# A change to a kernel

A Trainium2 kernel in Tile for eight cores. Each change is traced through the code before it is run; then its result is given, and at the end why.

## The inputs

From the reference program:

~~~python
kernel_name = 'mk_seq_postln_d1_jaxref_r4_d1227e'
~~~

The reference program's inputs, by name, type and shape, before any split over the cores:

~~~text
L0_attn_x: bfloat16 [4, 512, 512]
L0_attn_Wq: bfloat16 [512, 2048]
L0_attn_Wk: bfloat16 [512, 2048]
L0_attn_Wv: bfloat16 [512, 2048]
L0_attn_Wproj: bfloat16 [2048, 512]
L0_attn_q_rms_w: bfloat16 [128]
L0_attn_k_rms_w: bfloat16 [128]
L0_attn_subln_w: bfloat16 [128]
L0_ffn_w_router: bfloat16 [512, 8]
L0_ffn_w_fc: bfloat16 [8, 512, 512]
L0_ffn_w_proj: bfloat16 [8, 512, 512]
~~~

## The kernel

This version passes the check below.

~~~python
import math
import numpy as np
import concourse.bass as bass
from concourse import mybir
BF = mybir.dt.bfloat16
F32 = mybir.dt.float32
I32 = mybir.dt.int32
AF = mybir.ActivationFunctionType
ALU = mybir.AluOpType
AX = mybir.AxisListType
EPS = 1e-5
D = 128
NH = 8
NE = 8
SAFE_W = 34.0 / math.sqrt(D)
def input_shard_spec():
    return {
        "L0_attn_x": (("core_a", "core_b"), None, None),
        "L0_attn_Wq": (None, "hbm"),
        "L0_attn_Wk": (None, "hbm"),
        "L0_attn_Wv": (None, "hbm"),
        "L0_attn_Wproj": ("hbm", None),
    }
def _slope(h):
    return 2.0 ** (-0.5 * (h + 1))
def _groups(slot):
    if slot < 2:
        return [(j, j + 1, 128 * j + 64) for j in range(4)]
    return [(0, 2, 128), (2, 4, 384)]
def _bias_columns():
    cols = {}
    for h in range(4):
        for i in range(4):
            for (j0, j1, ref) in _groups(h):
                if j1 > i:
                    cols.setdefault((h, 128 * i - ref), len(cols))
    return cols
BCOLS = _bias_columns()
NB = len(BCOLS)
def _tables():
    import ml_dtypes
    p = np.arange(128, dtype=np.float64)
    t = np.zeros((8, 128, NB + 16 + 8), np.float32)
    for r in range(8):
        for (h, delta), c in BCOLS.items():
            t[r, :, c] = _slope(h + 8 * (r % 2)) * (p + delta)
        for i in range(4):
            for h in range(4, 8):
                f = np.exp(_slope(h + 8 * (r % 2)) * (p + 128 * i - 256)).astype(np.float32)
                t[r, :, NB + 4 * i + h - 4] = f.astype(ml_dtypes.bfloat16).astype(np.float32)
        for h in range(8):
            t[r, :, NB + 16 + h] = _slope(h + 8 * (r % 2))
    return t
def _const_matrices():
    c = np.zeros((128, 4, 128), np.float32)
    c[:, 0] = np.eye(128)
    for R in range(8):
        for q in range(16):
            for j in range(2):
                c[R * 16 + q, 1 + j, j * 64 + (R // 2) * 16 + q] = 1.0
    c[:, 3] = 1.0
    return c
def kernel(tc, ins, outs):
    nc = tc.nc
    import ml_dtypes
    x, Wq, Wk, Wv, Wp = (ins["L0_attn_" + n] for n in ("x", "Wq", "Wk", "Wv", "Wproj"))
    out = outs[0]
    nc.scalar.preload_act_table_set("natural_log_exp_and_others")
    pid = nc.sync.partition_id()
    cmat_d = nc.inline_tensor(_const_matrices().astype(ml_dtypes.bfloat16), name="cmat_d")
    tab_d = nc.inline_tensor(_tables(), name="tab_d")
    groups = [list(range(8))]
    with (
        tc.sbuf_pool(name="const", bufs=1) as cp,
        tc.sbuf_pool(name="wts", bufs=1) as wp,
        tc.sbuf_pool(name="work", bufs=2) as sp,
        tc.sbuf_pool(name="small", bufs=4) as sm,
        tc.psum_pool(name="ps", bufs=2) as ps,
    ):
        cm = cp.tile([128, 4, 128], BF, name="cm")
        xs = cp.tile([128, 4, 512], BF, name="xs")
        wqs = wp.tile([128, 4, 1024], BF, name="wqs")
        wks = wp.tile([128, 4, 1024], BF, name="wks")
        wvs = wp.tile([128, 4, 1024], BF, name="wvs")
        wps = wp.tile([128, 8, 512], BF, name="wps")
        rw = cp.tile([128, 3], BF, name="rw")
        rwb = cp.tile([128, 2, 128], BF, name="rwb")
        tab = cp.tile([128, NB + 24], F32, name="tab")
        xr = x[0].rearrange("(a p) c -> p a c", p=128)
        for i, n in enumerate(("q_rms_w", "k_rms_w")):
            nc.scalar.dma_start(out=rwb[:, i, :], in_=ins["L0_attn_" + n].rearrange("(o p) -> o p", o=1).broadcast_to([128, 128]))
        nc.sync.dma_start(out=xs[:, 0:2], in_=xr[:, 0:2])
        nc.scalar.dma_start(out=cm[:], in_=cmat_d[:])
        for i, n in enumerate(("q_rms_w", "k_rms_w", "subln_w")):
            nc.scalar.dma_start(out=rw[:, i : i + 1], in_=ins["L0_attn_" + n].rearrange("(p o) -> p o", o=1))
        def load(t, w, c0, c1):
            nc.sync.dma_start(out=t[:, :, c0:c1], in_=w.rearrange("(a p) c -> p a c", p=128)[:, :, c0:c1])
        load(wqs, Wq, 0, 256)
        load(wks, Wk, 0, 256)
        load(wvs, Wv, 0, 512)
        nc.sync.dma_start(out=tab[:], in_=tab_d[bass.ds(pid, 1)].rearrange("o p c -> (o p) c"))
        load(wqs, Wq, 256, 512)
        load(wks, Wk, 256, 512)
        load(wvs, Wv, 512, 1024)
        nc.sync.dma_start(out=xs[:, 2:4], in_=xr[:, 2:4])
        load(wqs, Wq, 512, 1024)
        load(wks, Wk, 512, 1024)
        nc.sync.dma_start(out=wps[:], in_=Wp.rearrange("(h p) c -> p h c", p=128))
        wr = cp.tile([128, 4, 8], BF, name="wr")
        nc.sync.dma_start(out=wr[:], in_=ins["L0_ffn_w_router"].rearrange("(a p) e -> p a e", p=128))
        wfc, wpj = [], []
        for e in range(NE):
            f = wp.tile([128, 4, 512], BF, name=f"wfc{e}")
            nc.sync.dma_start(out=f[:], in_=ins["L0_ffn_w_fc"][e].rearrange("(a p) d -> p a d", p=128))
            g = wp.tile([128, 4, 512], BF, name=f"wpj{e}")
            nc.sync.dma_start(out=g[:], in_=ins["L0_ffn_w_proj"][e].rearrange("(a p) d -> p a d", p=128))
            wfc.append(f)
            wpj.append(g)
        ident, msel, ones = cm[:, 0], (cm[:, 1], cm[:, 2]), cm[:, 3]
        wab = cp.tile([128, 128], F32, name="wab")
        nc.vector.tensor_mul(wab[:], rwb[:, 0], rwb[:, 1])
        wmx = cp.tile([128, 2], F32, name="wmx")
        nc.vector.tensor_reduce(wmx[:, 0:1], wab[:], AX.X, ALU.max, apply_absolute_value=True)
        safe = cp.tile([128, 1], F32, name="safe")
        nc.vector.tensor_scalar(safe[:], wmx[:, 0:1], SAFE_W, None, ALU.is_le)
        unsafe = cp.tile([1, 1], I32, name="unsafe")
        nc.vector.tensor_scalar(unsafe[:], wmx[0:1, 0:1], SAFE_W, None, ALU.is_gt)
        wqk0 = cp.tile([128, 1], F32, name="wqk0")
        nc.vector.scalar_tensor_tensor(wqk0[:], rw[:, 0:1], 1.0 / math.sqrt(D), rw[:, 1:2], ALU.mult, ALU.mult)
        wqk = cp.tile([128, 1], F32, name="wqk")
        nc.vector.tensor_mul(wqk[:], wqk0[:], safe[:])
        subw = cp.tile([128, 1], F32, name="subw")
        nc.vector.tensor_mul(subw[:], rw[:, 2:3], safe[:])
        iota8 = cp.tile([128, 8], F32, name="iota8")
        nc.gpsimd.iota(iota8[:], pattern=[[1, 8]], base=0, channel_multiplier=0, allow_small_or_imprecise_dtypes=True)
        xT = [cp.tile([128, 4, 256], BF, name=f"xT{p}") for p in range(2)]
        def xtrans(p):
            for cc_ in range(2):
                tp = ps.tile([128, 2, 2, 128], BF, name="tp", tag="S")
                for c in range(2):
                    for o in range(2):
                        nc.tensor.transpose(tp[:, c, o, :], xs[:, 2 * p + o, (2 * cc_ + c) * 128 : (2 * cc_ + c) * 128 + 128], ident)
                (nc.vector.tensor_copy if cc_ else nc.scalar.copy)(xT[p][:, 2 * cc_ : 2 * cc_ + 2, :], tp.rearrange("p c o t -> p c (o t)"))
        vx = cp.tile([128, 4, NH, 129], BF, name="vx")
        nc.gpsimd.memset(vx[:, :, 0:4, 128:129], 1.0)
        vfac = tab[:, NB : NB + 16].rearrange("p (i h) -> p i h", i=4)
        nc.gpsimd.tensor_copy(vx[:, :, 4:8, 128], vfac)
        khT = [cp.tile([128, 2, 512], BF, name=f"kh{u}") for u in range(4)]
        rkk = [cp.tile([128, 2, 4], F32, name=f"rk{u}") for u in range(4)]
        yT = [[cp.tile([128, 2, 256], BF, name=f"yT{p}{u}") for u in range(4)] for p in range(2)]
        everys = [cp.tile([128, 8, 512], BF, name=f"every{pc}") for pc in range(2)]
        st = {}
        def Q(n):
            p, u = divmod(n, 4)
            qp = ps.tile([128, 2, 256], F32, name="qp", tag="q", bufs=1)
            for o in range(2):
                for k in range(4):
                    nc.tensor.matmul(qp[:, o], wqs[:, k, (2 * u + o) * 128 : (2 * u + o) * 128 + 128], xT[p][:, k, :], start=k == 0, stop=k == 3)
            q2 = sp.tile([128, 2, 256], BF, name="q2")
            nc.scalar.activation(q2[:], qp[:], AF.Square)
            st["q", n] = qp, q2
        def K(n):
            p, u = divmod(n, 4)
            ts = slice(256 * p, 256 * p + 256)
            kp = ps.tile([128, 2, 256], F32, name="kp", tag="kv")
            for o in range(2):
                for k in range(4):
                    nc.tensor.matmul(kp[:, o], wks[:, k, (2 * u + o) * 128 : (2 * u + o) * 128 + 128], xT[p][:, k, :], start=k == 0, stop=k == 3)
            kh = khT[u][:, :, ts]
            (nc.vector.tensor_copy if p else nc.scalar.copy)(kh, kp[:])
            k2 = sp.tile([128, 2, 256], BF, name="k2")
            nc.vector.tensor_mul(k2[:], kh, kh)
            st["k", n] = k2
        def SS(n):
            qp, q2 = st.pop(("q", n))
            ss = ps.tile([128, 2, 256], F32, name="ss", tag="ss", bufs=1)
            nc.tensor.matmul(ss[:], ones, q2[:], start=True, stop=True)
            lq = sp.tile([128, 2, 256], F32, name="lq")
            nc.scalar.activation(lq[:], ss[:], AF.Ln, bias=EPS, scale=1.0 / D)
            rq = sp.tile([128, 2, 256], F32, name="rq")
            nc.scalar.activation(rq[:], lq[:], AF.Exp, scale=-0.5)
            qh = sp.tile([128, 2, 256], BF, name="qh")
            nc.vector.scalar_tensor_tensor(qh[:], qp[:], wqk[:], rq[:], ALU.mult, ALU.mult)
            st["qh", n] = qh
        def KS(n):
            p, u = divmod(n, 4)
            k2 = st.pop(("k", n))
            ks = ps.tile([128, 2, 2], F32, name="ks", tag="misc", bufs=1)
            for o in range(2):
                for i in range(2):
                    nc.tensor.matmul(ks[:, o, i : i + 1], k2[:, o, i * 128 : i * 128 + 128], ones[:, 0:1], start=True, stop=True)
            lk = sm.tile([128, 2, 2], F32, name="lk")
            nc.scalar.activation(lk[:], ks[:], AF.Ln, bias=EPS, scale=1.0 / D)
            nc.scalar.activation(rkk[u][:, :, 2 * p : 2 * p + 2], lk[:], AF.Exp, scale=-0.5)
        def V(p, g, o):
            i = 2 * p + o
            vp = ps.tile([128, 4, 128], F32, name="vp", tag="kv")
            for k in range(4):
                nc.tensor.matmul(vp[:], xT[p][:, k, o * 128 : o * 128 + 128], wvs[:, k, g * 512 : g * 512 + 512], start=k == 0, stop=k == 3)
            if g == 0:
                nc.vector.tensor_copy(vx[:, i, 0:4, 0:128], vp[:])
            else:
                nc.vector.tensor_tensor(vx[:, i, 4:8, 0:128], vp[:], vfac[:, i].unsqueeze(2).broadcast_to([128, 4, 128]), ALU.mult)
        def S(n, o, b):
            p, u = divmod(n, 4)
            h, qh = 2 * u + o, st["qh", n]
            sps = ps.tile([128, 2, 256], F32, name="sps", tag="S")
            pt = sp.tile([128, 2, 256], BF, name=f"pt{b}")
            diag = b == p
            for ii in range(2):
                i, f = 2 * b + ii, ii if diag else 0
                nc.tensor.matmul(sps[:, ii, 0 : 256 - 128 * f], khT[u][:, o, i * 128 : i * 128 + 128], qh[:, o, 128 * f : 256], start=True, stop=True)
            for ii in range(2):
                i, f = 2 * b + ii, ii if diag else 0
                w = 256 - 128 * f
                rk = rkk[u][:, o, i : i + 1]
                if h >= 4:
                    nc.scalar.activation(pt[:, ii, 0:w], sps[:, ii, 0:w], AF.Exp, scale=rk)
                else:
                    for (j0, j1, ref) in _groups(h):
                        a, e = max(j0, i, 2 * p), min(j1, 2 * p + 2)
                        if a >= e:
                            continue
                        col = BCOLS[(h, 128 * i - ref)]
                        sl = slice(128 * (a - 2 * p - f), 128 * (e - 2 * p - f))
                        nc.scalar.activation(pt[:, ii, sl], sps[:, ii, sl], AF.Exp, bias=tab[:, col : col + 1], scale=rk)
            if diag:
                nc.gpsimd.affine_select(out=pt[:, :, 0:128], in_=pt[:, :, 0:128], pattern=[[0, 2], [1, 128]], compare_op=ALU.is_ge, fill=0.0, base=0, channel_multiplier=-1)
            st["pt", n, o, b] = pt
        def PV(n, o):
            p, u = divmod(n, 4)
            h = 2 * u + o
            if o == 0:
                st["y1", n] = sp.tile([128, 2, 2, 128], BF, name="y1"), sm.tile([128, 4], F32, name="sq")
            y1, sq = st["y1", n]
            yp = ps.tile([128, 2, 129], F32, name="yp", tag="y", bufs=1)
            for jo in range(2):
                j = 2 * p + jo
                for i in range(j + 1):
                    f = i % 2 if i // 2 == p else 0
                    c0 = 128 * (jo - f)
                    nc.tensor.matmul(yp[:, jo, :], st["pt", n, o, i // 2][:, i % 2, c0 : c0 + 128], vx[:, i, h, :], start=i == 0, stop=i == j)
            rl = sm.tile([128, 2], F32, name="rl")
            nc.vector.reciprocal(rl[:], yp[:, :, 128])
            nc.vector.tensor_tensor(y1[:, o], yp[:, :, 0:128], rl[:].unsqueeze(2).broadcast_to([128, 2, 128]), ALU.mult)
            for jo in range(2):
                junk = sp.tile([128, 128], BF, name="junk")
                c = 2 * o + jo
                nc.vector.tensor_tensor_reduce(junk[:], y1[:, o, jo], y1[:, o, jo], 1.0, 0.0, ALU.mult, ALU.add, sq[:, c : c + 1])
        def N(n):
            y1, sq = st.pop(("y1", n))
            ly = sm.tile([128, 4], F32, name="ly")
            nc.scalar.activation(ly[:], sq[:], AF.Ln, bias=EPS, scale=1.0 / D)
            ry = sm.tile([128, 4], F32, name="ry")
            nc.scalar.activation(ry[:], ly[:], AF.Exp, scale=-0.5)
            yn = sp.tile([128, 4, 128], BF, name="yn")
            nc.gpsimd.tensor_tensor(yn[:], y1.rearrange("p o j d -> p (o j) d"), ry[:].unsqueeze(2).broadcast_to([128, 4, 128]), ALU.mult)
            st["yn", n] = yn
        def T(n):
            p, u = divmod(n, 4)
            yn = st.pop(("yn", n))
            tp = ps.tile([128, 512], BF, name="tp", tag="misc", bufs=1)
            for c in range(4):
                nc.tensor.transpose(tp[:, c * 128 : c * 128 + 128], yn[:, c, :], ident)
            nc.vector.tensor_scalar(yT[p][u].rearrange("p o t -> p (o t)"), tp[:], subw[:], None, ALU.mult)
        parts = [cp.tile([128, 2, 512], BF, name=f"part{pc}") for pc in range(2)]
        recvs = [cp.tile([128, 2, 512], BF, name=f"recv{pc}") for pc in range(2)]
        def PJ(pc, o):
            pp = ps.tile([128, 512], F32, name="pp", tag="kv")
            for h in range(NH):
                nc.tensor.matmul(pp[:], yT[pc][h // 2][:, h % 2, o * 128 : o * 128 + 128], wps[:, h, :], start=h == 0, stop=h == NH - 1)
            nc.vector.scalar_tensor_tensor(parts[pc][:, o, :], xs[:, 2 * pc + o, :], 0.5, pp[:], ALU.mult, ALU.add)
        def exchange(pc, between):
            recv = recvs[pc]
            with tc.collective(replica_groups=groups, shared_outs=[recv[:]], sems=1) as cc:
                inc = cc.remote_dma_broadcast_einops(recv[:], parts[pc][:], remote_sem=cc.sems[0], rearrange="R (S q) a f -> S (R q) a f")
                between()
                cc.wait_inc(cc.sems[0], inc, acquire=[recv[:]])
        x1f, wtok, x1Ts = {}, {}, {}
        def R1(pc):
            recv = recvs[pc]
            xp = ps.tile([128, 512], F32, name="xp", tag="y", bufs=1)
            for j in range(2):
                nc.tensor.matmul(xp[:], msel[j], recv[:, j, :], start=j == 0, stop=j == 1)
            x1 = cp.tile([128, 512], F32, name=f"x1_{pc}")
            x1b = sp.tile([128, 512], BF, name="x1b")
            layernorm(nc, sm, xp, [(nc.vector, x1b[:]), (nc.vector, x1[:])])
            x1f[pc] = x1
            st["x1b", pc] = x1b
        def R2(pc):
            x1b = st.pop(("x1b", pc))
            tp = ps.tile([128, 512], BF, name="tp", tag="misc", bufs=1)
            for c in range(4):
                nc.tensor.transpose(tp[:, c * 128 : c * 128 + 128], x1b[:, c * 128 : c * 128 + 128], ident)
            x1T = cp.tile([128, 4, 128], BF, name=f"x1T{pc}")
            nc.scalar.copy(x1T[:], tp.rearrange("p (c t) -> p c t", c=4))
            x1Ts[pc] = x1T
        def R3(pc):
            x1T = x1Ts[pc]
            lg = ps.tile([128, 8], F32, name="lg", tag="misc", bufs=1)
            for k in range(4):
                nc.tensor.matmul(lg[:], x1T[:, k], wr[:, k, :], start=k == 0, stop=k == 3)
            lgs = sm.tile([128, 8], F32, name="lgs")
            nc.vector.tensor_copy(lgs[:], lg[:])
            mx = sm.tile([128, 8], F32, name="mx")
            ix = sm.tile([128, 8], mybir.dt.uint32, name="ix")
            nc.vector.max_with_indices(mx[:], ix[:], lgs[:])
            ixf = sm.tile([128, 2], F32, name="ixf")
            nc.vector.tensor_copy(ixf[:], ix[:, 0:2])
            ed = sm.tile([128, 1], F32, name="ed")
            nc.vector.tensor_sub(ed[:], mx[:, 1:2], mx[:, 0:1])
            nc.scalar.activation(ed[:], ed[:], AF.Exp)
            p1 = sm.tile([128, 2], F32, name="p1")
            nc.vector.tensor_scalar(p1[:, 1:2], ed[:], 1.0, None, ALU.add)
            nc.vector.reciprocal(p1[:, 0:1], p1[:, 1:2])
            nc.vector.tensor_mul(p1[:, 1:2], p1[:, 0:1], ed[:])
            wa = sm.tile([128, 8], F32, name="wa")
            nc.vector.tensor_scalar(wa[:], iota8[:], ixf[:, 0:1], p1[:, 0:1], ALU.is_equal, ALU.mult)
            wb = sm.tile([128, 8], F32, name="wb")
            nc.vector.tensor_scalar(wb[:], iota8[:], ixf[:, 1:2], p1[:, 1:2], ALU.is_equal, ALU.mult)
            wt = cp.tile([128, 8], F32, name=f"wt{pc}")
            nc.vector.tensor_add(wt[:], wa[:], wb[:])
            wtok[pc] = wt
        def FC(pc, e):
            hp = ps.tile([128, 4, 128], F32, name="hp", tag="S")
            for d in range(4):
                for k in range(4):
                    nc.tensor.matmul(hp[:, d], wfc[e][:, k, d * 128 : d * 128 + 128], x1Ts[pc][:, k, :], start=k == 0, stop=k == 3)
            r = sp.tile([128, 4, 128], BF, name="r")
            nc.scalar.activation(r[:], hp[:], AF.Relu)
            hh = sp.tile([128, 4, 128], BF, name="hh")
            nc.vector.tensor_mul(hh[:], r[:], r[:])
            st["hh", pc, e] = hh
        def EP(pc, e):
            hh = st.pop(("hh", pc, e))
            yp = ps.tile([128, 512], F32, name="ype", tag="kv")
            for k in range(4):
                nc.tensor.matmul(yp[:], hh[:, k], wpj[e][:, k, :], start=k == 0, stop=k == 3)
            nc.vector.scalar_tensor_tensor(x1f[pc][:], yp[:], wtok[pc][:, e : e + 1], x1f[pc][:], ALU.mult, ALU.add)
        def LN2(pc):
            ob = cp.tile([128, 512], BF, name=f"ob{pc}")
            layernorm(nc, sm, x1f[pc], [(nc.vector, ob[:])])
            st["ob", pc] = ob
        def finish(pc, engs):
            ob, every = st["ob", pc], everys[pc]
            with tc.collective(replica_groups=groups, shared_outs=[every[:]], sems=1) as cc:
                inc = cc.remote_dma_broadcast_einops(every[:], ob[:], remote_sem=cc.sems[0], repeat="R p f -> S p R f")
                cc.wait_inc(cc.sems[0], inc, acquire=[every[:]])
            for j in range(2):
                a = 2 * pc + j
                for b in range(4):
                    engs[b % len(engs)].dma_start(
                        out=out[b, a * 128 : a * 128 + 128, :].rearrange("(r q) f -> q r f", q=16),
                        in_=every[j * 64 + b * 16 : j * 64 + b * 16 + 16],
                    )
        def slow_attention():
            slope = tab[:, NB + 16 : NB + 24]
            yS = everys[0]
            for h in range(NH):
                hs = slice(h * 128, h * 128 + 128)
                nrm = []
                for w, sc in ((wqs, wqk0[:]), (wks, 1.0)):
                    qp = ps.tile([128, 2, 256], F32, name="qp_s", tag="kv")
                    for p in range(2):
                        for k in range(4):
                            nc.tensor.matmul(qp[:, p], w[:, k, hs], xT[p][:, k, :], start=k == 0, stop=k == 3)
                    q2 = everys[1][:, 3]
                    nc.scalar.activation(q2, qp.rearrange("p a t -> p (a t)"), AF.Square)
                    ss = ps.tile([128, 512], F32, name="ss_s", tag="ss", bufs=1)
                    nc.tensor.matmul(ss[:], ones, q2, start=True, stop=True)
                    rq = sp.tile([128, 512], F32, name="rq_s", bufs=1)
                    nc.scalar.activation(rq[:], ss[:], AF.Ln, bias=EPS, scale=1.0 / D)
                    nc.scalar.activation(rq[:], rq[:], AF.Exp, scale=-0.5)
                    qn = sp.tile([128, 512], BF, name="qn_s")
                    nc.vector.scalar_tensor_tensor(qn[:], qp.rearrange("p a t -> p (a t)"), sc, rq[:], ALU.mult, ALU.mult)
                    nrm.append(qn)
                qn, kn = nrm
                vv = everys[1][:, 0].rearrange("p (i d) -> p i d", i=4)
                vp = ps.tile([128, 4, 128], F32, name="vp_s", tag="kv")
                for i in range(4):
                    for k in range(4):
                        nc.tensor.matmul(vp[:, i], xT[i // 2][:, k, (i % 2) * 128 : (i % 2) * 128 + 128], wvs[:, k, hs], start=k == 0, stop=k == 3)
                nc.vector.tensor_copy(vv, vp[:])
                tpy = ps.tile([128, 512], BF, name="tpy_s", tag="q", bufs=1)
                for j in range(4):
                    n = 128 * j + 128
                    sps = ps.tile([128, 512], F32, name="sps_s", tag="S")
                    nc.tensor.matmul(sps[:, 0:n], qn[:, j * 128 : j * 128 + 128], kn[:, 0:n], start=True, stop=True)
                    dm = sp.tile([128, 512], F32, name="dm_s", bufs=1)
                    nc.gpsimd.iota(dm[:], pattern=[[1, 512]], base=-128 * j, channel_multiplier=-1, allow_small_or_imprecise_dtypes=True)
                    sc = sp.tile([128, 512], F32, name="sc_s", bufs=1)
                    nc.vector.scalar_tensor_tensor(sc[:, 0:n], dm[:, 0:n], slope[:, h : h + 1], sps[:, 0:n], ALU.mult, ALU.add)
                    nc.gpsimd.affine_select(out=sc[:, 0:n], in_=sc[:, 0:n], pattern=[[-1, n]], compare_op=ALU.is_ge, fill=-1e30, base=128 * j, channel_multiplier=1)
                    m = sm.tile([128, 1], F32, name="m_s")
                    nc.vector.tensor_reduce(m[:], sc[:, 0:n], AX.X, ALU.max, negate=True)
                    l = sm.tile([128, 1], F32, name="l_s")
                    pr = everys[1][:, 1]
                    nc.scalar.activation(pr[:, 0:n], sc[:, 0:n], AF.Exp, bias=m[:], accum_out=l[:])
                    tp = ps.tile([128, 512], BF, name="tp_s", tag="misc", bufs=1)
                    for i in range(j + 1):
                        nc.tensor.transpose(tp[:, i * 128 : i * 128 + 128], pr[:, i * 128 : i * 128 + 128], ident)
                    pT = everys[1][:, 2]
                    nc.vector.tensor_copy(pT[:, 0:n], tp[:, 0:n])
                    yp = ps.tile([128, 128], F32, name="yp_s", tag="y", bufs=1)
                    for i in range(j + 1):
                        nc.tensor.matmul(yp[:], pT[:, i * 128 : i * 128 + 128], vv[:, i], start=i == 0, stop=i == j)
                    nc.vector.reciprocal(l[:], l[:])
                    y1 = sp.tile([128, 128], F32, name="y1_s", bufs=1)
                    nc.vector.tensor_scalar(y1[:], yp[:], l[:], None, ALU.mult)
                    s2 = sm.tile([128, 1], F32, name="s2_s")
                    yj = sp.tile([128, 128], BF, name="yj_s", bufs=1)
                    nc.scalar.activation(yj[:], y1[:], AF.Square, accum_out=s2[:])
                    nc.scalar.activation(s2[:], s2[:], AF.Ln, bias=EPS, scale=1.0 / D)
                    nc.scalar.activation(s2[:], s2[:], AF.Exp, scale=-0.5)
                    nc.vector.tensor_scalar(yj[:], y1[:], s2[:], None, ALU.mult)
                    nc.tensor.transpose(tpy[:, j * 128 : j * 128 + 128], yj[:], ident)
                nc.vector.tensor_scalar(yS[:, h], tpy[:], rw32[:], None, ALU.mult)
            for a in range(4):
                pp = ps.tile([128, 512], F32, name="pp_s", tag="kv")
                for h in range(NH):
                    nc.tensor.matmul(pp[:], yS[:, h, a * 128 : a * 128 + 128], wps[:, h, :], start=h == 0, stop=h == NH - 1)
                nc.vector.scalar_tensor_tensor(xs[:, a, :], pp[:], 2.0, xs[:, a, :], ALU.mult, ALU.add)
        rw32 = cp.tile([128, 1], F32, name="rw32")
        nc.vector.tensor_copy(rw32[:], rw[:, 2:3])
        xtrans(0)
        E = mybir.EngineType
        flag = nc.values_load(unsafe[0:1, 0:1], engines=[E.PE, E.Activation, E.DVE, E.Pool], min_val=0, max_val=1)
        with tc.If(flag > 0):
            xtrans(1)
            slow_attention()
        fill = {
            0: [lambda: V(0, 1, 0), lambda: xtrans(1)],
            1: [lambda: V(0, 1, 1)],
            2: [lambda: V(1, 0, 0)],
            3: [lambda: V(1, 0, 1)],
            4: [lambda: V(1, 1, 0), lambda: PJ(0, 0)],
            5: [lambda: PJ(0, 1), lambda: V(1, 1, 1)],
            6: [],
            7: [],
        }
        def slot(n):
            p = n // 4
            nxt = n + 1 < 8
            for b in range(p + 1):
                S(n, 0, b)
            if n:
                N(n - 1)
            if nxt:
                Q(n + 1)
            else:
                R2(0)
                R3(0)
                FC(0, 0)
            S(n, 1, 0)
            if nxt:
                K(n + 1)
                SS(n + 1)
            else:
                FC(0, 1)
            if p:
                S(n, 1, 1)
            PV(n, 0)
            if n:
                T(n - 1)
            for f in fill[n]:
                f()
            if nxt:
                KS(n + 1)
            else:
                EP(0, 0)
            PV(n, 1)
        with tc.manual_schedule():
            Q(0)
            K(0)
            SS(0)
            V(0, 0, 0)
            KS(0)
            V(0, 0, 1)
            for n in range(6):
                slot(n)
            exchange(0, lambda: slot(6))
            R1(0)
            slot(7)
            N(7)
            FC(0, 2)
            EP(0, 1)
            T(7)
            PJ(1, 0)
            PJ(1, 1)
            def moe0():
                for e in range(3, 6):
                    FC(0, e)
                    EP(0, e - 1)
            exchange(1, moe0)
            R1(1)
            FC(0, 6)
            EP(0, 5)
            R2(1)
            FC(0, 7)
            EP(0, 6)
            R3(1)
            FC(1, 0)
            EP(0, 7)
            LN2(0)
            FC(1, 1)
            EP(1, 0)
            finish(0, [nc.sync])
            for e in range(2, NE):
                FC(1, e)
                EP(1, e - 1)
            EP(1, NE - 1)
            LN2(1)
            finish(1, [nc.sync, nc.scalar])
def layernorm(nc, sm, src, dsts):
    st = sm.tile([128, 6], F32, name="st")
    nc.vector.bn_stats(st[:], src[:])
    mv = sm.tile([128, 2], F32, name="mv")
    nc.vector.bn_aggr(mv[:], st[:])
    lv = sm.tile([128, 1], F32, name="lv")
    nc.scalar.activation(lv[:], mv[:, 1:2], AF.Ln, bias=EPS)
    rv = sm.tile([128, 1], F32, name="rv")
    nc.scalar.activation(rv[:], lv[:], AF.Exp, scale=-0.5)
    for eng, dst in dsts:
        eng.tensor_scalar(dst, src[:], mv[:, 0:1], rv[:], ALU.subtract, ALU.mult)
~~~

## The check

Each version is built for the chip and then run in the instruction-level simulator with its race detector on. The run must end, and the outputs must be finite and agree with the reference within bounds. A version can fail by a data race, a semaphore race, a deadlock, NaN or inf, wrong values, a read of memory that it has not written, or a refusal by the build. The simulator fills memory that was never written with NaN and refuses most reads of bytes that still belong to an earlier tile. Tile gives a tile its slot at its first write; tiles of one tag take their slots in the order in which the code first writes them, while other ready work may be reordered; a deadlock over slots is found when the kernel is built.

## Change 1, to the kernel above

~~~diff
--- before.py
+++ after.py
@@ -52,13 +52,11 @@
             t[r, :, NB + 16 + h] = _slope(h + 8 * (r % 2))
     return t
 def _const_matrices():
-    c = np.zeros((128, 4, 128), np.float32)
-    c[:, 0] = np.eye(128)
+    c = np.zeros((128, 2, 128), np.float32)
     for R in range(8):
         for q in range(16):
             for j in range(2):
-                c[R * 16 + q, 1 + j, j * 64 + (R // 2) * 16 + q] = 1.0
-    c[:, 3] = 1.0
+                c[R * 16 + q, j, j * 64 + (R // 2) * 16 + q] = 1.0
     return c
 def kernel(tc, ins, outs):
     nc = tc.nc
@@ -77,22 +75,18 @@
         tc.sbuf_pool(name="small", bufs=4) as sm,
         tc.psum_pool(name="ps", bufs=2) as ps,
     ):
-        cm = cp.tile([128, 4, 128], BF, name="cm")
+        cm = cp.tile([128, 2, 128], BF, name="cm")
         xs = cp.tile([128, 4, 512], BF, name="xs")
         wqs = wp.tile([128, 4, 1024], BF, name="wqs")
         wks = wp.tile([128, 4, 1024], BF, name="wks")
         wvs = wp.tile([128, 4, 1024], BF, name="wvs")
         wps = wp.tile([128, 8, 512], BF, name="wps")
-        rw = cp.tile([128, 3], BF, name="rw")
-        rwb = cp.tile([128, 2, 128], BF, name="rwb")
+        rwb = cp.tile([128, 3, 128], BF, name="rwb")
         tab = cp.tile([128, NB + 24], F32, name="tab")
         xr = x[0].rearrange("(a p) c -> p a c", p=128)
-        for i, n in enumerate(("q_rms_w", "k_rms_w")):
-            nc.scalar.dma_start(out=rwb[:, i, :], in_=ins["L0_attn_" + n].rearrange("(o p) -> o p", o=1).broadcast_to([128, 128]))
         nc.sync.dma_start(out=xs[:, 0:2], in_=xr[:, 0:2])
-        nc.scalar.dma_start(out=cm[:], in_=cmat_d[:])
         for i, n in enumerate(("q_rms_w", "k_rms_w", "subln_w")):
-            nc.scalar.dma_start(out=rw[:, i : i + 1], in_=ins["L0_attn_" + n].rearrange("(p o) -> p o", o=1))
+            nc.gpsimd.dma_start(out=rwb[:, i, :], in_=ins["L0_attn_" + n].rearrange("(o p) -> o p", o=1).broadcast_to([128, 128]))
         def load(t, w, c0, c1):
             nc.sync.dma_start(out=t[:, :, c0:c1], in_=w.rearrange("(a p) c -> p a c", p=128)[:, :, c0:c1])
         load(wqs, Wq, 0, 256)
@@ -106,6 +100,7 @@
         load(wqs, Wq, 512, 1024)
         load(wks, Wk, 512, 1024)
         nc.sync.dma_start(out=wps[:], in_=Wp.rearrange("(h p) c -> p h c", p=128))
+        nc.sync.dma_start(out=cm[:], in_=cmat_d[:])
         wr = cp.tile([128, 4, 8], BF, name="wr")
         nc.sync.dma_start(out=wr[:], in_=ins["L0_ffn_w_router"].rearrange("(a p) e -> p a e", p=128))
         wfc, wpj = [], []
@@ -116,21 +111,29 @@
             nc.sync.dma_start(out=g[:], in_=ins["L0_ffn_w_proj"][e].rearrange("(a p) d -> p a d", p=128))
             wfc.append(f)
             wpj.append(g)
-        ident, msel, ones = cm[:, 0], (cm[:, 1], cm[:, 2]), cm[:, 3]
+        msel = (cm[:, 0], cm[:, 1])
+        onest = cp.tile([128, 128], BF, name="onest")
+        nc.gpsimd.memset(onest[:], 1.0)
+        identt = cp.tile([128, 128], BF, name="identt")
+        nc.gpsimd.affine_select(out=identt[:], in_=onest[:], pattern=[[1, 128]], compare_op=ALU.is_equal, fill=0.0, base=0, channel_multiplier=-1)
+        ident, ones = identt[:], onest[:]
         wab = cp.tile([128, 128], F32, name="wab")
         nc.vector.tensor_mul(wab[:], rwb[:, 0], rwb[:, 1])
-        wmx = cp.tile([128, 2], F32, name="wmx")
-        nc.vector.tensor_reduce(wmx[:, 0:1], wab[:], AX.X, ALU.max, apply_absolute_value=True)
+        wmx = cp.tile([128, 1], F32, name="wmx")
+        nc.vector.tensor_reduce(wmx[:], wab[:], AX.X, ALU.max, apply_absolute_value=True)
+        unsafe = cp.tile([1, 1], I32, name="unsafe")
+        nc.vector.tensor_scalar(unsafe[:], wmx[0:1, :], SAFE_W, None, ALU.is_gt)
         safe = cp.tile([128, 1], F32, name="safe")
-        nc.vector.tensor_scalar(safe[:], wmx[:, 0:1], SAFE_W, None, ALU.is_le)
-        unsafe = cp.tile([1, 1], I32, name="unsafe")
-        nc.vector.tensor_scalar(unsafe[:], wmx[0:1, 0:1], SAFE_W, None, ALU.is_gt)
+        nc.vector.tensor_scalar(safe[:], wmx[:], SAFE_W, None, ALU.is_le)
+        wjunk = cp.tile([128, 128], F32, name="wjunk")
         wqk0 = cp.tile([128, 1], F32, name="wqk0")
-        nc.vector.scalar_tensor_tensor(wqk0[:], rw[:, 0:1], 1.0 / math.sqrt(D), rw[:, 1:2], ALU.mult, ALU.mult)
+        nc.vector.tensor_tensor_reduce(wjunk[:], wab[:], ident, 1.0 / math.sqrt(D), 0.0, ALU.mult, ALU.add, wqk0[:])
+        subw0 = cp.tile([128, 1], F32, name="subw0")
+        nc.vector.tensor_tensor_reduce(wjunk[:], rwb[:, 2], ident, 1.0, 0.0, ALU.mult, ALU.add, subw0[:])
         wqk = cp.tile([128, 1], F32, name="wqk")
         nc.vector.tensor_mul(wqk[:], wqk0[:], safe[:])
         subw = cp.tile([128, 1], F32, name="subw")
-        nc.vector.tensor_mul(subw[:], rw[:, 2:3], safe[:])
+        nc.vector.tensor_mul(subw[:], subw0[:], safe[:])
         iota8 = cp.tile([128, 8], F32, name="iota8")
         nc.gpsimd.iota(iota8[:], pattern=[[1, 8]], base=0, channel_multiplier=0, allow_small_or_imprecise_dtypes=True)
         xT = [cp.tile([128, 4, 256], BF, name=f"xT{p}") for p in range(2)]
@@ -167,7 +170,7 @@
                 for k in range(4):
                     nc.tensor.matmul(kp[:, o], wks[:, k, (2 * u + o) * 128 : (2 * u + o) * 128 + 128], xT[p][:, k, :], start=k == 0, stop=k == 3)
             kh = khT[u][:, :, ts]
-            (nc.vector.tensor_copy if p else nc.scalar.copy)(kh, kp[:])
+            nc.vector.tensor_copy(kh, kp[:])
             k2 = sp.tile([128, 2, 256], BF, name="k2")
             nc.vector.tensor_mul(k2[:], kh, kh)
             st["k", n] = k2
@@ -185,7 +188,7 @@
         def KS(n):
             p, u = divmod(n, 4)
             k2 = st.pop(("k", n))
-            ks = ps.tile([128, 2, 2], F32, name="ks", tag="misc", bufs=1)
+            ks = ps.tile([128, 2, 2], F32, name="ks", tag="ss", bufs=1)
             for o in range(2):
                 for i in range(2):
                     nc.tensor.matmul(ks[:, o, i : i + 1], k2[:, o, i * 128 : i * 128 + 128], ones[:, 0:1], start=True, stop=True)
@@ -198,7 +201,7 @@
             for k in range(4):
                 nc.tensor.matmul(vp[:], xT[p][:, k, o * 128 : o * 128 + 128], wvs[:, k, g * 512 : g * 512 + 512], start=k == 0, stop=k == 3)
             if g == 0:
-                nc.vector.tensor_copy(vx[:, i, 0:4, 0:128], vp[:])
+                (nc.vector.tensor_copy if p else nc.scalar.copy)(vx[:, i, 0:4, 0:128], vp[:])
             else:
                 nc.vector.tensor_tensor(vx[:, i, 4:8, 0:128], vp[:], vfac[:, i].unsqueeze(2).broadcast_to([128, 4, 128]), ALU.mult)
         def S(n, o, b):
@@ -356,8 +359,8 @@
         def slow_attention():
             slope = tab[:, NB + 16 : NB + 24]
             yS = everys[0]
-            for h in range(NH):
-                hs = slice(h * 128, h * 128 + 128)
+            with tc.For_i(0, NH, 1) as h:
+                hs = bass.ds(h * 128, 128)
                 nrm = []
                 for w, sc in ((wqs, wqk0[:]), (wks, 1.0)):
                     qp = ps.tile([128, 2, 256], F32, name="qp_s", tag="kv")
@@ -389,7 +392,7 @@
                     dm = sp.tile([128, 512], F32, name="dm_s", bufs=1)
                     nc.gpsimd.iota(dm[:], pattern=[[1, 512]], base=-128 * j, channel_multiplier=-1, allow_small_or_imprecise_dtypes=True)
                     sc = sp.tile([128, 512], F32, name="sc_s", bufs=1)
-                    nc.vector.scalar_tensor_tensor(sc[:, 0:n], dm[:, 0:n], slope[:, h : h + 1], sps[:, 0:n], ALU.mult, ALU.add)
+                    nc.vector.scalar_tensor_tensor(sc[:, 0:n], dm[:, 0:n], slope[:, bass.ds(h, 1)], sps[:, 0:n], ALU.mult, ALU.add)
                     nc.gpsimd.affine_select(out=sc[:, 0:n], in_=sc[:, 0:n], pattern=[[-1, n]], compare_op=ALU.is_ge, fill=-1e30, base=128 * j, channel_multiplier=1)
                     m = sm.tile([128, 1], F32, name="m_s")
                     nc.vector.tensor_reduce(m[:], sc[:, 0:n], AX.X, ALU.max, negate=True)
@@ -414,17 +417,15 @@
                     nc.scalar.activation(s2[:], s2[:], AF.Exp, scale=-0.5)
                     nc.vector.tensor_scalar(yj[:], y1[:], s2[:], None, ALU.mult)
                     nc.tensor.transpose(tpy[:, j * 128 : j * 128 + 128], yj[:], ident)
-                nc.vector.tensor_scalar(yS[:, h], tpy[:], rw32[:], None, ALU.mult)
+                nc.vector.tensor_scalar(yS[:, bass.ds(h, 1)].rearrange("p o t -> p (o t)"), tpy[:], subw0[:], None, ALU.mult)
             for a in range(4):
                 pp = ps.tile([128, 512], F32, name="pp_s", tag="kv")
                 for h in range(NH):
                     nc.tensor.matmul(pp[:], yS[:, h, a * 128 : a * 128 + 128], wps[:, h, :], start=h == 0, stop=h == NH - 1)
                 nc.vector.scalar_tensor_tensor(xs[:, a, :], pp[:], 2.0, xs[:, a, :], ALU.mult, ALU.add)
-        rw32 = cp.tile([128, 1], F32, name="rw32")
-        nc.vector.tensor_copy(rw32[:], rw[:, 2:3])
         xtrans(0)
         E = mybir.EngineType
-        flag = nc.values_load(unsafe[0:1, 0:1], engines=[E.PE, E.Activation, E.DVE, E.Pool], min_val=0, max_val=1)
+        flag = nc.values_load(unsafe[0:1, 0:1], skip_runtime_bounds_check_because="only compared with 0")
         with tc.If(flag > 0):
             xtrans(1)
             slow_attention()
@@ -440,35 +441,39 @@
         }
         def slot(n):
             p = n // 4
-            nxt = n + 1 < 8
             for b in range(p + 1):
                 S(n, 0, b)
+            Q(n + 1)
+            if n:
+                PV(n - 1, 1)
+            K(n + 1)
+            SS(n + 1)
             if n:
                 N(n - 1)
-            if nxt:
-                Q(n + 1)
-            else:
-                R2(0)
-                R3(0)
-                FC(0, 0)
             S(n, 1, 0)
-            if nxt:
-                K(n + 1)
-                SS(n + 1)
-            else:
-                FC(0, 1)
+            PV(n, 0)
+            for f in fill[n]:
+                f()
             if p:
                 S(n, 1, 1)
-            PV(n, 0)
+            KS(n + 1)
             if n:
                 T(n - 1)
-            for f in fill[n]:
-                f()
-            if nxt:
-                KS(n + 1)
-            else:
-                EP(0, 0)
-            PV(n, 1)
+        def last_slot():
+            S(7, 0, 0)
+            S(7, 0, 1)
+            R2(0)
+            PV(6, 1)
+            R3(0)
+            FC(0, 0)
+            S(7, 1, 0)
+            N(6)
+            PV(7, 0)
+            S(7, 1, 1)
+            FC(0, 1)
+            T(6)
+            EP(0, 0)
+            PV(7, 1)
         with tc.manual_schedule():
             Q(0)
             K(0)
@@ -480,7 +485,7 @@
                 slot(n)
             exchange(0, lambda: slot(6))
             R1(0)
-            slot(7)
+            last_slot()
             N(7)
             FC(0, 2)
             EP(0, 1)
~~~

### Trace

1. The diff, in order.
- `_const_matrices`, `cm`: four planes become two; `msel` moves to planes 0 and 1.
- `rw` goes; `rwb` grows to [128, 3, 128], loaded by three `nc.gpsimd.dma_start` broadcasts. The `cm` load moves to `nc.sync`, after `wps`.
- `ident`, `ones` come from the new tiles `identt`, `onest`, written on GpSimd.
- `wmx` is one column; `wqk0`, `subw0` come from `tensor_tensor_reduce` against `ident`, with `wjunk`.
- `K` copies always on Vector; `V` with g 0, p 0 copies on Scalar.
- `ks` moves from tag "misc" to tag "ss" (bufs=1).
- `slow_attention` loops with `tc.For_i`; `rw32` becomes `subw0`; `values_load` arguments change.
- `slot` is reordered: PV(n-1, 1) moves into slot n, and fills run before T(n-1). `last_slot` replaces `slot(7)`.

2. Constants. `c[R*16+q, j, ...]` and `msel = (cm[:, 0], cm[:, 1])` agree. `affine_select` keeps `onest` where column minus partition equals 0, so `identt` is the identity. GpSimd writes SBUF only. The memset precedes it in code and Tile adds the wait. All 128 columns of both tiles are written before `xtrans(0)`.

3. Weights. All three `rwb` planes are written by DMA, source and destination both bf16 if the weights are, with stride-0 sources, which the Trainium skill's DMA page allows. `wab` times `ident`, summed along the row, leaves qw[p]*kw[p] on partition p, scaled by 1/sqrt(128), the old `wqk0`. `subw0` likewise gives subln_w[p]. `wjunk` is written twice on Vector and never read: a write-after-write on one engine that Tile tracks. `unsafe` reads `wmx[0:1, :]`, shape [1, 1].

4. Space. `cm` gives back 512 bytes per partition and `rwb` adds 256; `onest`, `identt`, `wjunk` add 256 + 256 + 512. Net growth is under 1 KiB.

5. Does tag "ss" with one slot lock? The order is SS(0), KS(0), SS(1), KS(1), ... up to KS(7). `ss` is last read by the Ln in SS, `ks` by the Ln in KS; each reader is issued before the next writer. No cycle.

6. `pt0`, two slots. First writes: (0,0), (0,1), (1,0), (1,1), ... S(1,0,0) takes the slot of (0,0), whose reader PV(0,0) stands in slot 0. PV(0,1), now in slot 1, reads (0,1) after S(1,0,0) but before S(1,1,0), which retakes that slot. Middle, `pt1`: S(5,0,1) takes (4,0)'s slot after PV(4,0); PV(4,1) precedes S(5,1,1). Last: S(7,0,0) comes before PV(6,1), which precedes S(7,1,0). It closes.

7. `y1`, `sq`. PV(n,0) allocates, PV(n,1) fills the second half in slot n+1, then N(n) pops. N(6) follows PV(6,1) in `last_slot`; N(7) follows PV(7,1). All four `sq` columns exist by then. Tag "y", one slot: PV(6,0), R1's `xp`, PV(6,1); `xp` is read by `layernorm` inside R1. No lock.

8. `qh`, two slots. SS(n+1) now comes before S(n,1,0): it takes qh(n-1)'s slot, whose last reader is S(n-1,1,·) in the previous slot. qh(n) stays intact.

9. Who writes `vx` before PV? PV(2,0) is head 4 and needs V(0,1,0), V(0,1,1): fills of slots 0 and 1. PV(4,0) needs V(1,0,0), V(1,0,1): slots 2 and 3. PV(6,0) needs V(1,1,0), V(1,1,1): slots 4 and 5. `xT[1]` is written by the slot 0 fill, and its first fast-path reader is V(1,0,0) in slot 2. All in time.

10. Who writes `yT` before PJ? The `fill` dictionary lies outside the printed changes, so it still holds `4: [lambda: V(1, 1, 0), lambda: PJ(0, 0)]`. PJ(0, 0) runs `for h in range(NH)` with `yT[pc][h // 2][:, h % 2, ...]`, reading yT[0][0] to yT[0][3]. The writer is T: T(n) writes `yT[p][u]` with p, u = divmod(n, 4), so yT[0][3] comes from T(3) alone.

T(0), T(1), T(2) stand in slots 1, 2, 3. T(3) stands in slot 4. The old slot had `T(n - 1)` and then `for f in fill[n]`. The new one has PV(n, 0), `for f in fill[n]: f()`, S(n, 1, 1), KS(n + 1), and only then `T(n - 1)`.

With n = 4: S(4,0,0), S(4,0,1), Q(5), PV(3,1), K(5), SS(5), N(3), S(4,1,0), PV(4,0), V(1,1,0), PJ(0,0), S(4,1,1), KS(5), T(3). PJ's matmuls for h = 6 and 7 take yT[0][3] as the stationary operand before any instruction has written it.

11. Could something else order or fill those bytes? Dependencies follow the order in which the code makes the accesses, so the later write by T(3) becomes a write after a read, not a producer. The block is under `tc.manual_schedule()`, so the written order is meant. yT[0][3] has its own name and a bufs=1 pool, and `slow_attention` does not touch it. It gets its slot only at T(3)'s write. So the read meets a tile without a write, on every core and schedule. PJ(0,1) in slot 5 follows T(3), so it is sound; PJ(1,·) follows T(7).

12. Remaining places. In `For_i`, `hs`, `bass.ds(h, 1)` on `slope` and on `yS` are run-time offsets with static sizes, and the `yS` slice reshapes to [128, 512], as `tpy` has. The Trainium skill does not say whether each operand takes such an offset. The default `values_load` reaches every engine; the new argument drops only the range test. Scalar's copy in V writes bf16 to SBUF, which is legal.

13. Forecast. The slots, tags and identity arithmetic close. The fault met first is certain: PJ(0, 0) in slot 4 reads yT[0][3] ahead of its only writer, T(3). It should show as a read of memory never written, at the build or in the simulator; NaN spreading from those bytes is the less likely label.

Verdict before the run: it reads memory that it has not written, or goes out of bounds (chance of passing: 3 in 100).

### Result

The version read memory that it had not written, or went out of bounds.

~~~text
concourse.bass_interp.WorkerFailure: Worker process crashed during simulation: 1 (exit code 1), 2 (exit code 1), 3 (exit code 1), 4 (exit code 1), 5 (exit code 1), 6 (exit code 1), 7 (exit code 1), 8 (exit code 1)
Worker 1 raised RuntimeError: Attempt to read data for sbuf tensor yT03_209 (id: 57) accessed memory that's uninitialized
(The other workers' errors are in this exception's `raised`, and on stderr.)
~~~

## Trying a fix

Step 10 found this fault. The message's yT03 is `yT[0][3]`, read by `PJ(0, 0)` in slot 4 before `T(3)`, its only writer. The 209 and id 57 are the tile's own labels. A repair must put `PJ(0, 0)` after `T(3)`; `fill[5]` does so and keeps the new slot order.

~~~diff
--- before.py
+++ after.py
@@ -435,6 +435,6 @@
             2: [lambda: V(1, 0, 0)],
             3: [lambda: V(1, 0, 1)],
-            4: [lambda: V(1, 1, 0), lambda: PJ(0, 0)],
-            5: [lambda: PJ(0, 1), lambda: V(1, 1, 1)],
+            4: [lambda: V(1, 1, 0)],
+            5: [lambda: PJ(0, 0), lambda: PJ(0, 1), lambda: V(1, 1, 1)],
             6: [],
             7: [],
~~~

T(3) ends slot 4, so both projections in slot 5 find yT[0][0] to yT[0][3] written, and both halves of parts[0] still precede exchange(0, ...). V(1, 1, 1) still precedes PV(6, 0). The three uses of tag "kv" in slot 5 each have their reader at once, so its two slots cannot lock, and no space is added. The last slot and the exchanges lie beyond the point of the crash, so a fault hidden there is the remaining risk. Chance of passing: 89 in 100.

The patched version passed the check.

The run confirms that the reordered slots, the exchanges and `last_slot` pass the check; the patched version was not run on a chip. The patch cures the fault and gives up only the place of `PJ(0, 0)` as filler between `PV(4, 0)` and `S(4, 1, 1)`. Moving `T(n - 1)` before the fill loop would also mend it. The forecast counts three uses of tag "kv" in slot 5; `kp` of `K(6)` makes four, and its reader too follows at once.

## Why change 1 failed

The deciding rule comes from the check's text: unwritten memory may as a rule not be read. In the passing kernel `T(n - 1)` stood before `for f in fill[n]`, which protected the same fill entry. A chip would be harmed too by the code's order: the matmuls would take whatever bytes lay there, and the projection of the first token block would be wrong.

The trace in hindsight. The forecast before the failing run was right. Step 10 decided it by listing the calls of slot 4; step 11 excluded another writer.

Step 11's words that the tile gets its slot only at the write of `T(3)` agree with the check's text. That the simulator named the tile shows only that the built kernel had an address for it, and the finding did not rest on this.

The result settles step 13's doubt between an unwritten read and NaN: the read was refused. The pass of the patched version settles, for the check, that the run-time offsets of `For_i` in step 12 build; whether the arm under `tc.If(flag > 0)` ran is not shown.

To carry over. When a change moves a list of filler calls past another call in a hand-ordered schedule, recheck for each filler which call writes every tile it reads, over all trips of its loop, and in which slot that call stands.
